# A change to a kernel

A Trainium2 kernel in raw Bass for eight cores. Each change is traced through the code before it is run; then its result is given, and at the end why.

## The inputs

From the reference program:

~~~python
kernel_name = 'mk_prb_d1_jaxref_2048_f94d7a'
def setup_inputs(seed: int = 0):
    np.random.seed(seed)
    _w = jnp.asarray
    def _L0_attn_setup():
        import jax, jax.numpy as jnp
        import numpy as np
        import math
        EMBED_DIM = 2048
        NUM_HEADS = 16
        HEAD_DIM = EMBED_DIM // NUM_HEADS
        ROPE_BASE = 10000.0
        def apply_rope(x):
            B, S, H, D = x.shape
            half = D // 2
            positions = jnp.arange(S, dtype=x.dtype)
            inv_freq = 1.0 / ROPE_BASE ** (jnp.arange(0, D, 2, dtype=x.dtype) / D)
            angles = positions[:, None] * inv_freq[None, :]
            sin = jnp.sin(angles)[None, :, None, :]
            cos = jnp.cos(angles)[None, :, None, :]
            x1, x2 = (x[..., :half], x[..., half:])
            return jnp.concatenate([x1 * cos - x2 * sin, x1 * sin + x2 * cos], axis=-1)
        key = jax.random.key(seed)
        ks = jax.random.split(key, 5)
        B, S, E = (2, 2048, EMBED_DIM)
        scale = 1.0 / math.sqrt(E)
        return {'x': jax.random.normal(ks[0], (B, S, E), dtype=jnp.float32), 'wq': jax.random.normal(ks[1], (E, E), dtype=jnp.float32) * scale, 'wk': jax.random.normal(ks[2], (E, E), dtype=jnp.float32) * scale, 'wv': jax.random.normal(ks[3], (E, E), dtype=jnp.float32) * scale, 'wo': jax.random.normal(ks[4], (E, E), dtype=jnp.float32) * scale}
    _L0_attn_in = _L0_attn_setup()
    def _L0_ffn_setup():
        import jax, jax.numpy as jnp
        import numpy as np
        B, S, D_IN, D_OUT = (4, 2048, 2048, 2048)
        EPS = 1e-10
        key = jax.random.key(seed)
        kx, kw, kb = jax.random.split(key, 3)
        x = jax.random.normal(kx, (B, S, D_IN), dtype=jnp.float32)
        weight = jax.random.normal(kw, (D_OUT, D_IN), dtype=jnp.float32) * 0.02
        bias = jax.random.normal(kb, (D_OUT,), dtype=jnp.float32) * 0.02
        return {'x': x, 'weight': weight, 'bias': bias}
    _L0_ffn_in = _L0_ffn_setup()
    _d = {
        "L0_attn_x": _L0_attn_in["x"],
        "L0_attn_wq": _L0_attn_in["wq"],
        "L0_attn_wk": _L0_attn_in["wk"],
        "L0_attn_wv": _L0_attn_in["wv"],
        "L0_attn_wo": _L0_attn_in["wo"],
        "L0_ffn_weight": _L0_ffn_in["weight"],
        "L0_ffn_bias": _L0_ffn_in["bias"],
    }
    _x0 = _d["L0_attn_x"]
    _d["L0_attn_x"] = jax.random.normal(jax.random.fold_in(jax.random.key(seed), 1), (8, 2048, 2048), dtype=_x0.dtype)
    del _x0
    return _d
~~~

## The kernel

This version passes the check below.

~~~python
import math
import numpy as np
import ml_dtypes
import concourse.bass as bass
import concourse.mybir as mybir
from concourse.bass_utils import run_bass_kernel_spmd
from contextlib import ExitStack
F32 = mybir.dt.float32
BF16 = mybir.dt.bfloat16
AF = mybir.ActivationFunctionType
ALU = mybir.AluOpType
AX = mybir.AxisListType
BF = ml_dtypes.bfloat16
E = 2048
S = 2048
H = 16
D = 128
NT = 16
CH = 4
NP = H // 2
INV_SQRT_D = 1.0 / math.sqrt(128.0)
LN_EPS = 1e-5
FFN_EPS = 1e-10
def make_ring():
    ring = []
    due = []
    for h in range(H):
        for c in range(CH):
            items = [("pair", h, c, j) for j in range(2 * c)]
            items += [("AB", h, c, 0), ("C", h, c, 0)]
            for it in items:
                ring.append(it)
                due = [(n - 1, x) for n, x in due]
                while due and due[0][0] == 0:
                    ring.append(due.pop(0)[1])
                if it[0] == "C":
                    due.append((3, ("RS", h, c, 0)))
    ring += [x for _, x in due]
    return ring
NET = 8
RING = make_ring()
R = len(RING)
IS_EXP = [k != "RS" for k, _, _, _ in RING]
EXP_OF = [sum(IS_EXP[:r]) for r in range(R)]
RING_OF_EXP = [r for r in range(R) if IS_EXP[r]]
NEXP = len(RING_OF_EXP)
POS = {RING[r]: r for r in range(R)}
FIRST_R = [min(r for r in range(R) if RING[r][1] == h) for h in range(H)]
def ring_pos(kind, h, c, j=0):
    return POS[(kind, h, c, j)]
MASK_DONE = {}
n_ = 0
for r_ in range(R):
    if RING[r_][0] == "AB":
        n_ += 2
        MASK_DONE[r_] = n_
    if RING[r_][0] == "C":
        n_ += 1
        MASK_DONE[r_] = n_
ADD_DONE = {}
FOLD_DONE = {}
DIAG_DONE = {}
n_ = 0
nd_ = 0
for r_ in range(R):
    k_, h_, c_, j_ = RING[r_]
    if k_ == "pair":
        if j_ == 0:
            ADD_DONE[r_] = n_ + 1
        else:
            n_ += 1
            ADD_DONE[r_] = n_
        if j_ == 2 * c_ - 1:
            n_ += 1
            FOLD_DONE[4 * h_ + c_] = n_
    if k_ == "AB" and c_:
        nd_ += 1
        DIAG_DONE[4 * h_ + c_] = nd_
UNITS = []
for c_ in range(CH):
    UNITS += [("K", 0, c_), ("Q", 0, c_), ("K", 1, c_), ("Q", 1, c_), ("V", 0, 2 * c_), ("V", 0, 2 * c_ + 1)]
NSTART = len(UNITS)
for g_ in range(1, NP):
    UNITS += [("V", g_, u) for u in range(8)]
    for h_ in (2 * g_, 2 * g_ + 1):
        UNITS += [("K", h_, c) for c in range(CH)] + [("Q", h_, c) for c in range(CH)]
QS_AT = NSTART + 24 * 3
UNITS.insert(QS_AT, ("QS", 0, 0))
NPROJ = len(UNITS)
UNITS += [("F", 0, m) for m in range(NT)]
UNIT_OF = {u: i for i, u in enumerate(UNITS)}
ROPES = [i for i, u in enumerate(UNITS) if u[0] in "KQ" and u[0] != "QS"]
ROPE_OF = {u: q for q, u in enumerate(ROPES)}
def last_unit_of_pair(kind, g):
    return max(i for i, u in enumerate(UNITS) if u[0] == kind and (u[1] == g if kind == "V" else u[1] // 2 == g))
FILL = [[] for _ in range(R)]
for g_ in range(NP):
    lo_ = FIRST_R[2 * g_]
    hi_ = FIRST_R[2 * g_ + 2] if g_ + 1 < NP else R
    if g_ + 1 < NP:
        first_ = min(i for i, u in enumerate(UNITS) if u[0] == "V" and u[1] == g_ + 1)
        units_ = list(range(first_, first_ + 24))
        if QS_AT == first_ - 1:
            units_ = [QS_AT] + units_
    else:
        lo_ += 8
        units_ = list(range(NPROJ, NPROJ + NT))
    steps_ = [(u, s) for u in units_ for s in range(1 if UNITS[u][0] == "QS" else 16)]
    n_it_ = hi_ - lo_
    for i_ in range(n_it_):
        a_ = len(steps_) * i_ // n_it_
        b_ = len(steps_) * (i_ + 1) // n_it_
        FILL[lo_ + i_] = steps_[a_:b_]
ENDS = [[u for u, s in f if s == (0 if UNITS[u][0] == "QS" else 15)] for f in FILL]
START = [("T", 0), ("T", 1), ("T", 2), ("T", 3)]
for c_ in range(CH):
    u_ = 6 * c_
    START += [("U", u_), ("U", u_ + 1)]
    for k_ in range(4):
        if c_ < 3:
            START.append(("T", 4 * c_ + 4 + k_))
        START.append(("U", u_ + 2 + k_))
NS = len(START)
def start_tile(k):
    return START[k][1] if 0 <= k < NS and START[k][0] == "T" else None
NQ = 32
QA_AT = {4 + 4 * k: k for k in range(NQ)}
QB_AT = {FIRST_R[6] + 26 + 5 * k: k for k in range(NQ)}
assert max(QA_AT) < FIRST_R[6] and max(QB_AT) < FIRST_R[14] - 8
P2_CB = [1, 1, 1, 1, 2, 2, 2, 2, 3, 3, 3, 3, 0, 0, 0, 0]
F_BUF = {0: 0, 1: 2, 2: 0, 3: 1}
O_BUF = {0: 2, 1: 1, 2: 2, 3: 0}
def build_nc():
    nc = bass.Bass("TRN2", target_bir_lowering=False)
    x_d = nc.dram_tensor("x", [S, E], F32, kind="ExternalInput").ap()
    wq_d = nc.dram_tensor("wq", [E, E], F32, kind="ExternalInput").ap()
    wk_d = nc.dram_tensor("wk", [E, E], F32, kind="ExternalInput").ap()
    wv_d = nc.dram_tensor("wv", [E, E], F32, kind="ExternalInput").ap()
    wo_d = nc.dram_tensor("wo", [E, E], F32, kind="ExternalInput").ap()
    wf_d = nc.dram_tensor("wf", [E, E], F32, kind="ExternalInput").ap()
    bias_d = nc.dram_tensor("fbias", [1, E], F32, kind="ExternalInput").ap()
    tab_d = nc.dram_tensor("tab", [128, 2 * S], F32, kind="ExternalInput").ap()
    tri_d = nc.dram_tensor("tri", [128, 128], BF16, kind="ExternalInput").ap()
    one_d = nc.dram_tensor("one", [128, 128], BF16, kind="ExternalInput").ap()
    idn_d = nc.dram_tensor("idn", [128, 128], BF16, kind="ExternalInput").ap()
    onf_d = nc.dram_tensor("onf", [128, 128], F32, kind="ExternalInput").ap()
    y_d = nc.dram_tensor("y", [S, E], F32, kind="ExternalOutput").ap()
    outT_d = nc.dram_tensor("outT_scr", [H, 128, S], BF16, kind="Internal").ap()
    wtT_d = nc.dram_tensor("wtT_scr", [NT, 128, E], BF16, kind="Internal").ap()
    yp_d = nc.dram_tensor("yp_scr", [NT, 128, 512], F32, kind="Internal").ap()
    ctx = ExitStack()
    def area(names_shapes):
        st = ExitStack()
        return st, [st.enter_context(nc.sbuf_tensor(n, s, d)) for n, s, d in names_shapes]
    with ctx:
        keep = lambda st: ctx.push(st.pop_all())
        st, (xnT, tri, one, idn, onf, epsv, bias3, accw, accr, scl, thr, nthr) = area([
            ("xnT", [128, NT * S], BF16), ("tri_s", [128, 128], BF16), ("one_s", [128, 128], BF16),
            ("idn_s", [128, 128], BF16), ("onf_s", [128, 128], F32), ("epsv", [128, 1], F32),
            ("bias3", [128, 1], F32), ("accw", [128, NQ], F32), ("accr", [128, 1], F32),
            ("scl", [128, 1], F32), ("thr", [128, 1], F32), ("nthr", [128, 1], F32)])
        keep(st)
        st, t = area([(f"mv{i}", [128, 2], F32) for i in range(4)] + [(f"rstd{i}", [128, 1], F32) for i in range(4)]
                     + [(f"nb{i}", [128, 1], F32) for i in range(4)] + [(f"st6{i}", [128, 24], F32) for i in range(2)])
        mv, rstd, nb, st6 = t[0:4], t[4:8], t[8:12], t[12:14]
        keep(st)
        st, (wk, wq, wv, v0) = area([("wk_s", [128, NT * 256], BF16), ("wq_s", [128, NT * 256], BF16),
                                     ("wv_s", [128, NT * 256], BF16), ("v0", [128, NT * 256], BF16)])
        st.close()
        st, (wb0, wb2) = area([("wb0", [128, NT * 512], BF16), ("wb2", [128, NT * 512], BF16)])
        keep(st)
        st, (tab,) = area([("tab_s", [128, 2 * S], F32)])
        st.close()
        st, (wb1,) = area([("wb1", [128, NT * 512], BF16)])
        keep(st)
        WB = [wb0, wb1, wb2]
        st, t = area([(f"{n}{i}", [128, S], BF16) for i in (1, 0, 2) for n in ("kT", "qT")] + [("v1", [128, NT * 256], BF16)])
        kT = [t[2], t[0], t[4]]
        qT = [t[3], t[1], t[5]]
        V = [v0, t[6]]
        st.close()
        st, OT = area([(f"ot{i}", [128, S], BF16) for i in range(8)])
        keep(st)
        st, t = area([(f"rr{i}", [128, 1024], BF16) for i in range(3)] + [(f"tt{i}", [128, 1024], BF16) for i in range(2)])
        RR, TT = t[0:3], t[3:5]
        st.close()
        st, t = area([("ot8", [128, S], BF16), ("ot9", [128, S], BF16), ("bs0", [128, 512], F32)])
        OT += t[0:2]
        bs0 = t[2]
        keep(st)
        st, t = area([(f"xst{i}", [128, E], F32) for i in range(4)] + [(f"xnn{i}", [128, E], BF16) for i in range(2)])
        XS, XN = t[0:4], t[4:6]
        st.close()
        att = ([(f"et{i}", [128, 1024], BF16) for i in range(NET)] + [("acc", [128, 1024], F32)]
               + [(f"accf{i}", [128, 512], BF16) for i in range(2)] + [(f"accd{i}", [128, 384], BF16) for i in range(2)]
               + [("lnr", [128, 512], F32)] + [(f"inv{i}", [128, 512], F32) for i in range(2)]
               + [(f"oT{i}", [128, S], BF16) for i in range(2)]
               + [(f"wst{i}", [128, 1024], F32) for i in range(2)] + [(f"qt{i}", [128, 1024], BF16) for i in range(2)]
               + [("wtT", [128, 1024], BF16)])
        st, t = area(att)
        ET, t = t[0:NET], t[NET:]
        acc, ACCF, ACCD, lnr, INV, oT, WST, QT, wtT = t[0], t[1:3], t[3:5], t[5], t[6:8], t[8:10], t[10:12], t[12:14], t[14]
        st.close()
        st, t = area([(f"ot{10 + i}", [128, S], BF16) for i in range(4)]
                     + [("bs1", [128, 512], F32), ("padb", [128, 7680 // 2 + (NET - 6) * 1024], BF16)]
                     + [(f"poT{i}", [128, S], BF16) for i in range(2)]
                     + [(f"xa{i}", [128, 512], F32) for i in range(4)] + [(f"ob{i}", [128, 512], F32) for i in range(3)])
        OT += t[0:4]
        BS, XA, OB = [bs0, t[4]], t[8:12], t[12:15]
        keep(st)
        pst = ExitStack()
        TP = [pst.enter_context(nc.psum_tensor(f"tp{i}", [128, 1024], BF16)) for i in range(4)]
        pst.close()
        SC = [ctx.enter_context(nc.psum_tensor(f"sc{i}", [128, 1024], F32)) for i in range(2)]
        PJ = [ctx.enter_context(nc.psum_tensor(f"pj{i}", [128, 512], F32)) for i in range(2)]
        PV = [ctx.enter_context(nc.psum_tensor(f"pv{i}", [128, 512], F32)) for i in range(2)]
        BANKS = [SC[0][:, 0:512], SC[0][:, 512:1024], SC[1][:, 0:512], SC[1][:, 512:1024],
                 PJ[0][:, :], PJ[1][:, :], PV[0][:, :], PV[1][:, :]]
        sem = lambda n: ctx.enter_context(nc.semaphore(n))
        pS, pP, pU, pT, p2F, p2O = [sem(n) for n in ("pS", "pP", "pU", "pT", "p2F", "p2O")]
        aE, aI, aU, aT, aR, aN, aQ = [sem(n) for n in ("aE", "aI", "aU", "aT", "aR", "aN", "aQ")]
        vM, vA, vD, vC, vX, vR, vN = [sem(n) for n in ("vM", "vA", "vD", "vC", "vX", "vR", "vN")]
        v0s, vSt, vAg, vNb, vT, vQs, vTh, vQ, v2 = [sem(n) for n in ("v0s", "vSt", "vAg", "vNb", "vT", "vQs", "vTh", "vQ", "v2")]
        gB = sem("gB")
        dX = [sem(f"dX{i}") for i in range(4)]
        dC, dTab = sem("dC"), sem("dTab")
        dWk, dWq, dWv = sem("dWk"), sem("dWq"), sem("dWv")
        dSo = [sem("dSo0"), sem("dSo1")]
        dWf = [sem("dWf0"), sem("dWf1")]
        dTw, dSw = sem("dTw"), sem("dSw")
        dWB = [sem(f"dWB{i}") for i in range(3)]
        dWO = [sem(f"dWO{i}") for i in range(3)]
        dXa = [sem(f"dXa{i}") for i in range(4)]
        dOb = [sem(f"dOb{i}") for i in range(3)]
        dOT = sem("dOT")
        dBs = [sem("dBs0"), sem("dBs1")]
        NCONST = 4 * 16
        def cols(t, off, n, width):
            return bass.AP(t, off, [[width, 128], [1, n]])
        with nc.Block("main") as block:
            @block.tensor
            def _(e):
                def transpose_tile(t):
                    if t == 0:
                        e.wait_ge(dC, NCONST)
                    e.wait_ge(aN, t + 1)
                    for hf in range(2):
                        if t >= 2:
                            e.wait_ge(aT if hf == 0 else vT, t - 1)
                        for b in range(8):
                            mm = e.transpose(TP[(2 * t + hf) % 4][:, b * 128:(b + 1) * 128],
                                             XN[t % 2][:, (8 * hf + b) * 128:(8 * hf + b + 1) * 128], idn[:, :])
                        mm.then_inc(pT, 1)
                def unit_step(u, s):
                    kind, a, c = UNITS[u]
                    bank = PJ[u % 2]
                    if s == 0:
                        if u >= 2 and u < NPROJ + 2:
                            e.wait_ge(aU, u - 1)
                        elif u >= 2:
                            e.wait_ge(v2, u - 1 - NPROJ)
                    if kind == "QS":
                        e.wait_ge(vQs, 1)
                        e.matmul(bank[:, 0:1], onf[:, :], accr[:, :], start=True, stop=True).then_inc(pU, 1)
                        return
                    if kind == "F":
                        if u == NPROJ and s == 0:
                            e.wait_ge(dWB[0], 16)
                        mm = e.matmul(bank[:, :], cols(xnT, s * S + c * 128, 128, NT * S),
                                      cols(WB[0], s * 512, 512, NT * 512), start=(s == 0), stop=(s == 15))
                    elif kind == "V":
                        if s == 0:
                            e.wait_ge(dWv, 16 * (a + 1))
                            if u < NSTART:
                                e.wait_ge(aT, 2 * c + 2)
                                e.wait_ge(vT, 2 * c + 2)
                        for k in (2 * s, 2 * s + 1):
                            tile, eb = 2 * c + k // 16, k % 16
                            mm = e.matmul(bank[:, (k // 16) * 256:(k // 16 + 1) * 256],
                                          cols(xnT, eb * S + tile * 128, 128, NT * S),
                                          cols(wv, eb * 256, 256, NT * 256), start=(eb == 0), stop=(eb == 15))
                    else:
                        if s == 0:
                            e.wait_ge(dWk if kind == "K" else dWq, 16 * (a // 2 + 1))
                            if u < NSTART:
                                e.wait_ge(aT, 4 * c + 4)
                                e.wait_ge(vT, 4 * c + 4)
                        w = wk if kind == "K" else wq
                        mm = e.matmul(bank[:, :], cols(w, s * 256 + (a % 2) * 128, 128, NT * 256),
                                      cols(xnT, s * S + c * 512, 512, NT * S), start=(s == 0), stop=(s == 15))
                    if s == 15:
                        mm.then_inc(pU, 1)
                def scores(r):
                    kind, h, c, j = RING[r]
                    sc = SC[r % 2]
                    if r >= 2:
                        e.wait_ge(aE, r - 1)
                    if kind == "RS":
                        ci = 4 * h + c
                        rab = ring_pos("AB", h, c)
                        ab = ET[EXP_OF[rab] % NET]
                        cc = ET[EXP_OF[ring_pos("C", h, c)] % NET]
                        e.wait_ge(vM, MASK_DONE[ring_pos("C", h, c)])
                        if c:
                            e.wait_ge(vA, FOLD_DONE[ci])
                            e.wait_ge(vD, DIAG_DONE[ci])
                            e.matmul(sc[:, 0:512], one[:, :], ACCF[ci % 2][:, :], start=True, stop=False)
                            e.matmul(sc[:, 128:512], one[:, :], ACCD[ci % 2][:, :], start=False, stop=False)
                            e.matmul(sc[:, 0:128], one[:, :], ab[:, 0:128], start=False, stop=False)
                        else:
                            e.matmul(sc[:, 0:512], one[:, :], ab[:, 0:512], start=True, stop=False)
                            e.matmul(sc[:, 128:512], one[:, :], ab[:, 512:896], start=False, stop=False)
                        e.matmul(sc[:, 384:512], one[:, :], ab[:, 896:1024], start=False, stop=False)
                        e.matmul(sc[:, 256:512], one[:, :], cc[:, 0:256], start=False, stop=True).then_inc(pS, 1)
                        return
                    k_, q_ = kT[h % 3], qT[h % 3]
                    e.wait_ge(vR, ROPE_OF[UNIT_OF[("Q", h, c)]] + 1)
                    kt = lambda i: k_[:, i * 128:(i + 1) * 128]
                    q0 = c * 512
                    if kind == "pair":
                        e.matmul(sc[:, 0:512], kt(2 * j), q_[:, q0:q0 + 512], start=True, stop=True)
                        e.matmul(sc[:, 512:1024], kt(2 * j + 1), q_[:, q0:q0 + 512], start=True, stop=True).then_inc(pS, 1)
                    elif kind == "AB":
                        e.matmul(sc[:, 0:512], kt(4 * c), q_[:, q0:q0 + 512], start=True, stop=True)
                        e.matmul(sc[:, 512:896], kt(4 * c + 1), q_[:, q0 + 128:q0 + 512], start=True, stop=True)
                        e.matmul(sc[:, 896:1024], kt(4 * c + 3), q_[:, q0 + 384:q0 + 512], start=True, stop=True).then_inc(pS, 1)
                    else:
                        e.matmul(sc[:, 0:256], kt(4 * c + 2), q_[:, q0 + 256:q0 + 512], start=True, stop=True).then_inc(pS, 1)
                def values(r):
                    kind, h, c, j = RING[r]
                    ci = 4 * h + c
                    pv = PV[ci % 2]
                    et = ET[EXP_OF[r] % NET]
                    first = kind == "pair" and j == 0 or kind == "AB" and c == 0
                    if first:
                        if ci >= 2:
                            e.wait_ge(vN, ci - 1)
                        e.wait_ge(aU, last_unit_of_pair("V", h // 2) + 1)
                    e.wait_ge(aE, r + 1)
                    if kind in ("AB", "C"):
                        e.wait_ge(vM, MASK_DONE[r])
                    v = lambda i: cols(V[(h // 2) % 2], i * 256 + (h % 2) * 128, 128, NT * 256)
                    if kind == "pair":
                        e.matmul(pv[:, :], v(2 * j), et[:, 0:512], start=first, stop=False)
                        e.matmul(pv[:, :], v(2 * j + 1), et[:, 512:1024], start=False, stop=False).then_inc(pP, 1)
                    elif kind == "AB":
                        e.matmul(pv[:, :], v(4 * c), et[:, 0:512], start=first, stop=False)
                        e.matmul(pv[:, 128:512], v(4 * c + 1), et[:, 512:896], start=False, stop=False)
                        e.matmul(pv[:, 384:512], v(4 * c + 3), et[:, 896:1024], start=False, stop=False).then_inc(pP, 1)
                    else:
                        e.matmul(pv[:, 256:512], v(4 * c + 2), et[:, 0:256], start=False, stop=True).then_inc(pP, 1)
                for ev, x in START:
                    if ev == "T":
                        transpose_tile(x)
                    else:
                        for s in range(16):
                            unit_step(x, s)
                scores(0)
                scores(1)
                for i in range(R):
                    if i + 2 < R:
                        scores(i + 2)
                    if i and IS_EXP[i - 1]:
                        values(i - 1)
                    for u, s in FILL[i]:
                        unit_step(u, s)
                def ffn_group(n):
                    cb = P2_CB[n]
                    if n % 4 == 0:
                        e.wait_ge(dWB[F_BUF[cb]], {1: 16, 2: 32, 3: 16}[cb])
                    for t in range(4):
                        b = (n % 2) * 4 + t
                        tt = (n % 4) * 4 + t
                        if n == 0:
                            e.wait_ge(aE, R)
                        elif n == 1:
                            if t < 2:
                                e.wait_ge(v2, NT)
                            else:
                                e.wait_ge(vN, 4 * H)
                        else:
                            e.wait_ge(v2, NT + 4 * (n - 2) + t + 1)
                        for s in range(16):
                            mm = e.matmul(BANKS[b], cols(xnT, s * S + tt * 128, 128, NT * S),
                                          cols(WB[F_BUF[cb]], s * 512, 512, NT * 512), start=(s == 0), stop=False)
                    mm.then_inc(p2F, 1)
                def out_group(n):
                    cb = P2_CB[n]
                    if n == 0:
                        e.wait_ge(dOT, 14 * 16)
                    if n % 4 == 0:
                        e.wait_ge(dWO[O_BUF[cb]], {1: 16, 2: 16, 3: 16, 0: 32}[cb])
                    for t in range(4):
                        b = (n % 2) * 4 + t
                        tt = (n % 4) * 4 + t
                        if cb == 0:
                            e.wait_ge(v2, NT + 4 * (n - 2) + t + 1)
                        for hh in range(H):
                            src = OT[hh] if hh < 14 else oT[hh % 2]
                            mm = e.matmul(BANKS[b], src[:, tt * 128:(tt + 1) * 128],
                                          cols(WB[O_BUF[cb]], hh * 512, 512, NT * 512),
                                          start=(cb == 0 and hh == 0), stop=(hh == H - 1))
                        mm.then_inc(p2O, 1)
                ffn_group(0)
                for n in range(1, 12):
                    ffn_group(n)
                    out_group(n - 1)
                for n in range(11, 16):
                    out_group(n)
            @block.scalar
            def _(e):
                def rstd_of(t):
                    e.wait_ge(vAg, t + 1)
                    if t == 0:
                        e.wait_ge(v0s, 2)
                    if t >= 4:
                        e.wait_ge(aN, t - 3)
                    e.activation(out=rstd[t % 4][:, :], in_=mv[t % 4][:, 1:2], func=AF.Ln,
                                 bias=epsv[:, :]).then_inc(aR, 1)
                    e.wait_ge(aR, 2 * t + 1)
                    e.activation(out=rstd[t % 4][:, :], in_=rstd[t % 4][:, :], func=AF.Exp,
                                 scale=-0.5).then_inc(aR, 1)
                def normalize(t):
                    e.wait_ge(vNb, t + 1)
                    e.wait_ge(aR, 2 * t + 2)
                    if t >= 2:
                        e.wait_ge(pT, 2 * (t - 2) + 2)
                    e.activation(out=XN[t % 2][:, :], in_=XS[t % 4][:, :], func=AF.Identity,
                                 scale=rstd[t % 4][:, :], bias=nb[t % 4][:, :]).then_inc(aN, 1)
                def evac_first_half(t):
                    e.wait_ge(pT, 2 * t + 1)
                    e.activation(out=bass.AP(xnT, t * 128, [[NT * S, 128], [S, 8], [1, 128]]),
                                 in_=TP[(2 * t) % 4][:, :], func=AF.Copy).then_inc(aT, 1)
                def evac_unit(u):
                    kind, a, c = UNITS[u]
                    e.wait_ge(pU, u + 1)
                    if kind == "QS":
                        e.activation(out=scl[:, :], in_=PJ[u % 2][:, 0:1], func=AF.Copy,
                                     scale=1.0 / float(E * E)).then_inc(aU, 1)
                    elif kind == "V":
                        if a >= 2:
                            e.wait_ge(pP, EXP_OF[ring_pos("C", 2 * (a - 2) + 1, 3)] + 1)
                        e.activation(out=cols(V[a % 2], 2 * c * 256, 512, NT * 256), in_=PJ[u % 2][:, :],
                                     func=AF.Copy).then_inc(aU, 1)
                    else:
                        q = ROPE_OF[u]
                        if q >= 3:
                            e.wait_ge(vX, q - 2)
                        e.activation(out=RR[q % 3][:, 0:512], in_=PJ[u % 2][:, :], func=AF.Copy).then_inc(aU, 1)
                def exps(r):
                    kind, h, c, j = RING[r]
                    sc = SC[r % 2]
                    if kind == "RS":
                        ci = 4 * h + c
                        e.wait_ge(pS, r + 1)
                        if ci:
                            e.wait_ge(aI, ci)
                        e.activation(out=lnr[:, :], in_=sc[:, 0:512], func=AF.Ln).then_inc(aE, 1)
                        e.wait_ge(aE, r + 1)
                        if ci >= 2:
                            e.wait_ge(vN, ci - 1)
                        e.activation(out=INV[ci % 2][:, :], in_=lnr[:, :], func=AF.Exp, scale=-1.0).then_inc(aI, 1)
                        return
                    x = EXP_OF[r]
                    if x >= NET:
                        rp = RING_OF_EXP[x - NET]
                        kp, hp, cp, jp = RING[rp]
                        e.wait_ge(pP, x - NET + 1)
                        if kp == "pair":
                            e.wait_ge(vA, ADD_DONE[rp])
                        else:
                            e.wait_ge(pS, ring_pos("RS", hp, cp) + 1)
                            if kp == "AB" and cp:
                                e.wait_ge(vD, DIAG_DONE[4 * hp + cp])
                    e.wait_ge(pS, r + 1)
                    n = 256 if kind == "C" else 1024
                    e.activation(out=ET[x % NET][:, 0:n], in_=sc[:, 0:n], func=AF.Exp, scale=INV_SQRT_D,
                                 bias=bias3[:, :]).then_inc(aE, 1)
                def magnitudes(k):
                    e.wait_ge(dWf[k % 2], 16 * (k // 2 + 1))
                    if k:
                        e.wait_ge(aQ, k)
                    e.activation(out=QT[0][:, :], in_=WST[k % 2][:, :], func=AF.Abs,
                                 accum_out=accw[:, k:k + 1]).then_inc(aQ, 1)
                for k in range(-4, NS):
                    if k >= 0:
                        ev, x = START[k]
                        if ev == "T":
                            evac_first_half(x)
                        else:
                            evac_unit(x)
                    t = start_tile(k + 2)
                    if t is not None:
                        normalize(t)
                    t = start_tile(k + 3)
                    if t is not None:
                        rstd_of(t)
                exps(0)
                exps(1)
                for i in range(R):
                    if i + 2 < R:
                        exps(i + 2)
                    for u in ENDS[i]:
                        if u < NPROJ:
                            evac_unit(u)
                    if i in QA_AT:
                        magnitudes(QA_AT[i])
                e.wait_ge(pS, R)
                e.wait_ge(pP, NEXP)
                e.wait_ge(vN, 4 * H)
                e.dma_start(out=BS[1][:, :], in_=bass.AP(bias_d.tensor, 512, [[0, 128], [1, 512]])).then_inc(dBs[1], 16)
                for hh in range(4, 14):
                    if hh == 4:
                        e.wait_ge(dSo[0], 7 * 16)
                        e.wait_ge(dSo[1], 7 * 16)
                    e.dma_start(out=OT[OT_ORDER[hh]][:, :],
                                in_=bass.AP(outT_d.tensor, OT_ORDER[hh] * 128 * S, [[S, 128], [1, S]])).then_inc(dOT, 16)
                for n in range(4 * NT):
                    cb, tt = P2_CB[n // 4], (n % 16)
                    a = NT + n
                    e.wait_ge(v2, a + 1)
                    e.dma_start(out=bass.AP(y_d.tensor, tt * 128 * E + cb * 512, [[E, 128], [1, 512]]),
                                in_=OB[a % 3][:, :]).then_inc(dOb[a % 3], 16)
                for b in range(3):
                    e.wait_ge(dOb[b], 16 * len([a for a in range(5 * NT) if a % 3 == b]))
            @block.vector
            def _(e):
                def stats(t):
                    e.wait_ge(dX[t % 4], 16 * (t // 4 + 1))
                    if t >= 2:
                        e.wait_ge(vAg, t - 1)
                    for j in range(4):
                        bn = e.bn_stats(st6[t % 2][:, 6 * j:6 * j + 6], XS[t % 4][:, 512 * j:512 * (j + 1)])
                    bn.then_inc(vSt, 1)
                    e.wait_ge(vSt, t + 1)
                    if t >= 4:
                        e.wait_ge(vNb, t - 3)
                        e.wait_ge(aR, 2 * (t - 4) + 2)
                    e.bn_aggr(mv[t % 4][:, :], st6[t % 2][:, :]).then_inc(vAg, 1)
                def mean_term(t):
                    e.wait_ge(aR, 2 * t + 2)
                    e.wait_ge(vAg, t + 1)
                    if t >= 4:
                        e.wait_ge(aN, t - 3)
                    e.tensor_scalar(out=nb[t % 4][:, :], in0=mv[t % 4][:, 0:1], scalar1=rstd[t % 4][:, :],
                                    scalar2=-1.0, op0=ALU.mult, op1=ALU.mult).then_inc(vNb, 1)
                def evac_second_half(t):
                    e.wait_ge(pT, 2 * t + 2)
                    e.tensor_copy(bass.AP(xnT, 8 * S + t * 128, [[NT * S, 128], [S, 8], [1, 128]]),
                                  bass.AP(TP[(2 * t + 1) % 4], 0, [[1024, 128], [128, 8], [1, 128]])).then_inc(vT, 1)
                def rotate(u):
                    kind, h, c = UNITS[u]
                    q = ROPE_OF[u]
                    rr, tt = RR[q % 3], TT[q % 2]
                    e.wait_ge(aU, u + 1)
                    e.tensor_copy(rr[0:64, 512:1024], rr[64:128, 0:512]).then_inc(vC, 1)
                    e.tensor_copy(rr[64:128, 512:1024], rr[0:64, 0:512]).then_inc(vC, 1)
                    if q == 0:
                        e.wait_ge(dTab, 16)
                    if q >= 2:
                        e.wait_ge(vR, q - 1)
                    e.wait_ge(vC, 2 * q + 2)
                    e.tensor_tensor(out=tt[:, :], in0=rr[:, :], in1=tab[:, c * 1024:(c + 1) * 1024],
                                    op=ALU.mult).then_inc(vX, 1)
                    if h >= 3 and c == 0:
                        e.wait_ge(pS, ring_pos("C", h - 3, 3) + 1)
                    e.wait_ge(vX, q + 1)
                    dst = kT[h % 3] if kind == "K" else qT[h % 3]
                    e.tensor_tensor(out=dst[:, c * 512:(c + 1) * 512], in0=tt[:, 0:512], in1=tt[:, 512:1024],
                                    op=ALU.add).then_inc(vR, 1)
                def after_exp(r):
                    kind, h, c, j = RING[r]
                    ci = 4 * h + c
                    et = ET[EXP_OF[r] % NET]
                    e.wait_ge(aE, r + 1)
                    if kind == "pair" and j > 0:
                        n = ADD_DONE[r]
                        prev = ET[EXP_OF[ring_pos("pair", h, c, 0)] % NET] if j == 1 else acc
                        if n > 1:
                            e.wait_ge(vA, n - 1)
                        e.tensor_tensor(out=acc[:, :], in0=prev[:, :], in1=et[:, :], op=ALU.add).then_inc(vA, 1)
                        if j == 2 * c - 1:
                            e.wait_ge(vA, n)
                            if ci >= 2:
                                e.wait_ge(pS, ring_pos("RS", (ci - 2) // 4, (ci - 2) % 4) + 1)
                            e.tensor_tensor(out=ACCF[ci % 2][:, :], in0=acc[:, 0:512], in1=acc[:, 512:1024],
                                            op=ALU.add).then_inc(vA, 1)
                    elif kind == "AB":
                        tri2 = bass.AP(tri, 0, [[128, 128], [0, 2], [1, 128]])
                        blk = bass.AP(et, 0, [[1024, 128], [512, 2], [1, 128]])
                        e.tensor_tensor(out=blk, in0=blk, in1=tri2, op=ALU.mult).then_inc(vM, 1)
                        e.tensor_tensor(out=et[:, 896:1024], in0=et[:, 896:1024], in1=tri[:, :], op=ALU.mult).then_inc(vM, 1)
                        if c:
                            e.wait_ge(vM, MASK_DONE[r])
                            if ci >= 2:
                                e.wait_ge(pS, ring_pos("RS", (ci - 2) // 4, (ci - 2) % 4) + 1)
                            e.tensor_tensor(out=ACCD[ci % 2][:, :], in0=et[:, 128:512], in1=et[:, 512:896],
                                            op=ALU.add).then_inc(vD, 1)
                    elif kind == "C":
                        e.tensor_tensor(out=et[:, 0:128], in0=et[:, 0:128], in1=tri[:, :], op=ALU.mult).then_inc(vM, 1)
                def normalize_out(r):
                    _, h, c, _ = RING[r]
                    ci = 4 * h + c
                    e.wait_ge(pP, EXP_OF[ring_pos("C", h, c)] + 1)
                    e.wait_ge(aI, ci + 1)
                    if h >= 2 and c == 0:
                        e.wait_ge(dSo[h % 2], 16 * (h // 2))
                    e.tensor_tensor(out=oT[h % 2][:, c * 512:(c + 1) * 512], in0=PV[ci % 2][:, :],
                                    in1=INV[ci % 2][:, :], op=ALU.mult).then_inc(vN, 1)
                def ternary(k):
                    if k == 0:
                        e.wait_ge(aU, QS_AT + 1)
                        e.tensor_scalar(out=thr[:, :], in0=scl[:, :], scalar1=0.5, scalar2=0.5 * FFN_EPS,
                                        op0=ALU.mult, op1=ALU.add).then_inc(vTh, 1)
                        e.wait_ge(vTh, 1)
                        e.tensor_scalar(out=nthr[:, :], in0=thr[:, :], scalar1=-1.0, scalar2=None,
                                        op0=ALU.mult).then_inc(vTh, 1)
                        e.wait_ge(vTh, 2)
                    e.wait_ge(dWf[k % 2], 16 * ((NQ + k) // 2 + 1))
                    if k:
                        e.wait_ge(dTw, 16 * k)
                        e.wait_ge(vQ, 3 * k)
                    e.tensor_scalar(out=QT[0][:, :], in0=WST[k % 2][:, :], scalar1=thr[:, :], scalar2=scl[:, :],
                                    op0=ALU.is_gt, op1=ALU.mult).then_inc(vQ, 1)
                    e.tensor_scalar(out=QT[1][:, :], in0=WST[k % 2][:, :], scalar1=nthr[:, :], scalar2=scl[:, :],
                                    op0=ALU.is_lt, op1=ALU.mult).then_inc(vQ, 1)
                    e.wait_ge(vQ, 3 * k + 2)
                    e.tensor_tensor(out=QT[0][:, :], in0=QT[0][:, :], in1=QT[1][:, :], op=ALU.subtract).then_inc(vQ, 1)
                def out_tile(a):
                    if a < NT:
                        e.wait_ge(pU, NPROJ + a + 1)
                        bank = PJ[(NPROJ + a) % 2][:, :]
                    else:
                        n = a - NT
                        e.wait_ge(p2O, n + 1)
                        bank = BANKS[((n // 4) % 2) * 4 + n % 4]
                    if a < 4 * NT:
                        e.wait_ge(gB, a + 1)
                    else:
                        e.wait_ge(dXa[a % 4], 16 * (a // 4 + 1))
                    if a >= 3:
                        e.wait_ge(dOb[a % 3], 16 * (a // 3))
                    e.tensor_tensor(out=OB[a % 3][:, :], in0=bank, in1=XA[a % 4][:, :], op=ALU.add).then_inc(v2, 1)
                e.memset(epsv[:, :], LN_EPS).then_inc(v0s, 1)
                e.memset(bias3[:, :], -3.0).then_inc(v0s, 1)
                for k in range(-4, NS):
                    if k >= 0:
                        ev, x = START[k]
                        if ev == "T":
                            evac_second_half(x)
                        elif UNITS[x][0] in ("K", "Q"):
                            rotate(x)
                    t = start_tile(k + 3)
                    if t is not None:
                        mean_term(t)
                    t = start_tile(k + 4)
                    if t is not None:
                        stats(t)
                after_exp(0)
                for i in range(R):
                    if i + 1 < R:
                        if IS_EXP[i + 1]:
                            after_exp(i + 1)
                        else:
                            normalize_out(i + 1)
                    for u in ENDS[i - 1] if i else []:
                        if UNITS[u][0] in ("K", "Q"):
                            rotate(u)
                        elif UNITS[u][0] == "F":
                            out_tile(UNITS[u][2])
                    if i == max(QA_AT) + 2:
                        e.wait_ge(aQ, NQ)
                        e.tensor_reduce(out=accr[:, :], in_=accw[:, :], axis=AX.X, op=ALU.add).then_inc(vQs, 1)
                    if i in QB_AT:
                        ternary(QB_AT[i])
                for u in ENDS[R - 1]:
                    out_tile(UNITS[u][2])
                for n in range(4 * NT):
                    out_tile(NT + n)
            @block.gpsimd
            def _(e):
                def load_w(t, d, g, s):
                    e.dma_start(out=t[:, :], in_=bass.AP(d.tensor, g * 256, [[E, 128], [E * 128, NT], [1, 256]])).then_inc(s, 16)
                def load_wo(cb, buf):
                    e.dma_start(out=WB[buf][:, :],
                                in_=bass.AP(wo_d.tensor, cb * 512, [[E, 128], [E * 128, NT], [1, 512]])).then_inc(dWO[buf], 16)
                def add_bias(a):
                    cb = 0 if a < NT else P2_CB[(a - NT) // 4]
                    if a % NT == 0:
                        e.wait_ge(dBs[cb % 2], 16 * (cb // 2 + 1))
                    e.wait_ge(dXa[a % 4], 16 * (a // 4 + 1))
                    e.tensor_tensor(out=XA[a % 4][:, :], in0=XA[a % 4][:, :], in1=BS[cb % 2][:, :], op=ALU.add).then_inc(gB, 1)
                e.wait_ge(dX[2], 16)
                load_w(wk, wk_d, 0, dWk)
                load_w(wq, wq_d, 0, dWq)
                load_w(wv, wv_d, 0, dWv)
                for g in range(1, NP):
                    if g == 1:
                        e.wait_ge(pU, NSTART)
                    else:
                        e.wait_ge(pU, last_unit_of_pair("V", g - 1) + 1)
                    load_w(wv, wv_d, g, dWv)
                    e.wait_ge(pU, last_unit_of_pair("K", g - 1) + 1)
                    load_w(wk, wk_d, g, dWk)
                    e.wait_ge(pU, last_unit_of_pair("Q", g - 1) + 1)
                    load_w(wq, wq_d, g, dWq)
                e.wait_ge(vX, len(ROPES))
                load_wo(1, 1)
                for a in range(4 * NT):
                    add_bias(a)
                    if a == NT + 11:
                        e.wait_ge(p2F, 4)
                        load_wo(2, 2)
                    if a == 2 * NT + 11:
                        e.wait_ge(p2F, 8)
                        load_wo(3, 0)
                    if a == 3 * NT + 3:
                        e.wait_ge(p2O, 2 * NT)
                        load_wo(0, 2)
            @block.sync
            def _(e):
                def load_wf(k):
                    kk = k % NQ
                    if k == 0:
                        e.wait_ge(aN, NT)
                        e.wait_ge(pT, 2 * NT)
                    if k >= 2 and k - 2 < NQ:
                        e.wait_ge(aQ, k - 1)
                    elif k >= 2:
                        e.wait_ge(vQ, 3 * (k - 2 - NQ) + 2)
                    e.dma_start(out=WST[k % 2][:, :],
                                in_=bass.AP(wf_d.tensor, (kk // 2) * 128 * E + (kk % 2) * 1024, [[E, 128], [1, 1024]])
                                ).then_inc(dWf[k % 2], 16)
                def load_wt(cb, buf):
                    e.dma_start(out=WB[buf][:, :],
                                in_=bass.AP(wtT_d.tensor, cb * 512, [[E, 128], [E * 128, NT], [1, 512]])).then_inc(dWB[buf], 16)
                def load_xa(a):
                    if a >= 4:
                        e.wait_ge(v2, a - 3)
                    n = a - NT
                    if a < NT:
                        src = bass.AP(x_d.tensor, a * 128 * E, [[E, 128], [1, 512]])
                    elif P2_CB[n // 4] > 0:
                        src = bass.AP(x_d.tensor, (n % 16) * 128 * E + P2_CB[n // 4] * 512, [[E, 128], [1, 512]])
                    else:
                        if n == 3 * NT:
                            for b in range(3):
                                e.wait_ge(dOb[b], 16 * len([m for m in range(NT) if m % 3 == b]))
                        src = bass.AP(yp_d.tensor, (n % 16) * 128 * 512, [[512, 128], [1, 512]])
                    e.dma_start(out=XA[a % 4][:, :], in_=src).then_inc(dXa[a % 4], 16)
                def load_bias(cb):
                    e.dma_start(out=BS[cb % 2][:, :], in_=bass.AP(bias_d.tensor, cb * 512, [[0, 128], [1, 512]])).then_inc(dBs[cb % 2], 16)
                for t, d in ((idn, idn_d), (tri, tri_d), (one, one_d), (onf, onf_d)):
                    e.dma_start(out=t[:, :], in_=d).then_inc(dC, 16)
                for t in range(NT):
                    if t >= 4:
                        e.wait_ge(aN, t - 3)
                    e.dma_start(out=XS[t % 4][:, :], in_=bass.AP(x_d.tensor, t * 128 * E, [[E, 128], [1, E]])).then_inc(dX[t % 4], 16)
                    if t == 3:
                        e.dma_start(out=tab[:, :], in_=tab_d).then_inc(dTab, 16)
                load_wf(0)
                load_wf(1)
                nload = 2
                for i in range(R):
                    if i in QA_AT:
                        load_wf(nload)
                        nload += 1
                    k = QB_AT.get(i - 1)
                    if k is not None:
                        e.wait_ge(vQ, 3 * k + 3)
                        if k:
                            e.wait_ge(dSw, 16 * k)
                        e.dma_start_transpose(bass.AP(wtT, 0, [[1024, 128], [128, 8], [1, 128]]), QT[0][:, :]).then_inc(dTw, 16)
                        if nload < 2 * NQ:
                            load_wf(nload)
                            nload += 1
                    k = QB_AT.get(i - 2)
                    if k is not None:
                        e.wait_ge(dTw, 16 * (k + 1))
                        e.dma_start(out=bass.AP(wtT_d.tensor, (8 * (k % 2)) * 128 * E + (k // 2) * 128,
                                                [[E, 128], [128 * E, 8], [1, 128]]),
                                    in_=bass.AP(wtT, 0, [[1024, 128], [128, 8], [1, 128]])).then_inc(dSw, 16)
                    if RING[i][0] == "RS" and RING[i][2] == 3 and RING[i][1] < 14:
                        h = RING[i][1]
                        e.wait_ge(vN, 4 * h + 4)
                        e.dma_start(out=bass.AP(outT_d.tensor, h * 128 * S, [[S, 128], [1, S]]), in_=oT[h % 2][:, :]).then_inc(dSo[h % 2], 16)
                    if i == FIRST_R[14]:
                        e.wait_ge(dSw, 16 * NQ)
                        e.wait_ge(pU, NPROJ)
                        load_wt(0, 0)
                        e.wait_ge(vQ, 3 * NQ)
                        e.wait_ge(dTw, 16 * NQ)
                        e.wait_ge(vR, len(ROPES))
                        load_bias(0)
                        for a in range(4):
                            load_xa(a)
                    if i == FIRST_R[14] + 6:
                        e.wait_ge(pP, EXP_OF[ring_pos("C", 13, 3)] + 1)
                        load_wt(1, 2)
                        e.wait_ge(pS, ring_pos("C", 13, 3) + 1)
                        e.wait_ge(vR, len(ROPES))
                        e.wait_ge(dSo[0], 16 * 5)
                        e.wait_ge(dSo[1], 16 * 5)
                        for hh in range(4):
                            e.dma_start(out=OT[OT_ORDER[hh]][:, :],
                                        in_=bass.AP(outT_d.tensor, OT_ORDER[hh] * 128 * S, [[S, 128], [1, S]])).then_inc(dOT, 16)
                    for u in ENDS[i - 1] if i else []:
                        if UNITS[u][0] == "F":
                            m = UNITS[u][2]
                            e.wait_ge(v2, m + 1)
                            e.dma_start(out=bass.AP(yp_d.tensor, m * 128 * 512, [[512, 128], [1, 512]]),
                                        in_=OB[m % 3][:, :]).then_inc(dOb[m % 3], 16)
                            load_xa(m + 4)
                for u in ENDS[R - 1]:
                    m = UNITS[u][2]
                    e.wait_ge(v2, m + 1)
                    e.dma_start(out=bass.AP(yp_d.tensor, m * 128 * 512, [[512, 128], [1, 512]]),
                                in_=OB[m % 3][:, :]).then_inc(dOb[m % 3], 16)
                    load_xa(m + 4)
                e.wait_ge(pU, NPROJ + NT)
                load_wt(2, 0)
                for a in range(NT + 4, 5 * NT):
                    load_xa(a)
                    if a == 2 * NT - 1:
                        e.wait_ge(gB, NT)
                        load_bias(2)
                    if a == 2 * NT + 3:
                        e.wait_ge(p2O, NT)
                        load_wt(3, 1)
                        e.wait_ge(gB, 2 * NT)
                        load_bias(3)
                for b in range(3):
                    e.wait_ge(dOb[b], 16 * len([a for a in range(5 * NT) if a % 3 == b]))
    return nc
OT_ORDER = [0, 1, 8, 9, 2, 3, 4, 5, 6, 7, 10, 11, 12, 13]
def _consts():
    pos = np.arange(S, dtype=np.float64)
    invf = 1.0 / (10000.0 ** (np.arange(0, D, 2, dtype=np.float64) / D))
    ang = invf[:, None] * pos[None, :]
    cos = np.cos(ang).astype(np.float32)
    sin = np.sin(ang).astype(np.float32)
    c2 = np.concatenate([cos, cos], axis=0).reshape(128, CH, 1, 512)
    s2 = np.concatenate([-sin, sin], axis=0).reshape(128, CH, 1, 512)
    tab = np.ascontiguousarray(np.concatenate([c2, s2], axis=2).reshape(128, 2 * S))
    tri = np.triu(np.ones((128, 128), np.float32)).astype(BF)
    one = np.ones((128, 128), BF)
    idn = np.eye(128, dtype=np.float32).astype(BF)
    onf = np.ones((128, 128), np.float32)
    return tab, tri, one, idn, onf
def kernel(L0_attn_x, L0_attn_wq, L0_attn_wk, L0_attn_wv, L0_attn_wo,
           L0_ffn_weight, L0_ffn_bias):
    x = np.ascontiguousarray(np.asarray(L0_attn_x, dtype=np.float32))
    wq = np.ascontiguousarray(np.asarray(L0_attn_wq, dtype=np.float32))
    wk = np.ascontiguousarray(np.asarray(L0_attn_wk, dtype=np.float32))
    wv = np.ascontiguousarray(np.asarray(L0_attn_wv, dtype=np.float32))
    wo = np.ascontiguousarray(np.asarray(L0_attn_wo, dtype=np.float32))
    wf = np.ascontiguousarray(np.asarray(L0_ffn_weight, dtype=np.float32))
    fb = np.ascontiguousarray(np.asarray(L0_ffn_bias, dtype=np.float32)).reshape(1, E)
    tab, tri, one, idn, onf = _consts()
    nc = build_nc()
    in_maps = []
    for b in range(8):
        in_maps.append({
            "x": x[b], "wq": wq, "wk": wk, "wv": wv, "wo": wo, "wf": wf,
            "fbias": fb, "tab": tab, "tri": tri, "one": one, "idn": idn, "onf": onf,
        })
    res = run_bass_kernel_spmd(nc, in_maps, core_ids=list(range(8)))
    out = np.stack([np.asarray(r["y"], dtype=np.float32) for r in res.results], axis=0)
    return out
~~~

## The check

Each version is built for the chip and then run in the instruction-level simulator with its race detector on. The run must end, and the outputs must be finite and agree with the reference within bounds. A version can fail by a data race, a semaphore race, a deadlock, NaN or inf, wrong values, a read of memory that it has not written, or a refusal by the build. The simulator fills memory that was never written with NaN and refuses most reads of bytes that still belong to an earlier tile.

## Change 1, to the kernel above

~~~diff
--- before.py
+++ after.py
@@ -219,11 +219,12 @@
         sem = lambda n: ctx.enter_context(nc.semaphore(n))
         pS, pP, pU, pT, p2F, p2O = [sem(n) for n in ("pS", "pP", "pU", "pT", "p2F", "p2O")]
         aE, aI, aU, aT, aR, aN, aQ = [sem(n) for n in ("aE", "aI", "aU", "aT", "aR", "aN", "aQ")]
-        vM, vA, vD, vC, vX, vR, vN = [sem(n) for n in ("vM", "vA", "vD", "vC", "vX", "vR", "vN")]
+        vM, vA, vD, vX, vR, vN = [sem(n) for n in ("vM", "vA", "vD", "vX", "vR", "vN")]
         v0s, vSt, vAg, vNb, vT, vQs, vTh, vQ, v2 = [sem(n) for n in ("v0s", "vSt", "vAg", "vNb", "vT", "vQs", "vTh", "vQ", "v2")]
         gB = sem("gB")
         dX = [sem(f"dX{i}") for i in range(4)]
         dC, dTab = sem("dC"), sem("dTab")
+        dHs = [sem(f"dHs{i}") for i in range(3)]
         dWk, dWq, dWv = sem("dWk"), sem("dWq"), sem("dWv")
         dSo = [sem("dSo0"), sem("dSo1")]
         dWf = [sem("dWf0"), sem("dWf1")]
@@ -553,13 +554,11 @@
                     q = ROPE_OF[u]
                     rr, tt = RR[q % 3], TT[q % 2]
                     e.wait_ge(aU, u + 1)
-                    e.tensor_copy(rr[0:64, 512:1024], rr[64:128, 0:512]).then_inc(vC, 1)
-                    e.tensor_copy(rr[64:128, 512:1024], rr[0:64, 0:512]).then_inc(vC, 1)
                     if q == 0:
                         e.wait_ge(dTab, 16)
                     if q >= 2:
                         e.wait_ge(vR, q - 1)
-                    e.wait_ge(vC, 2 * q + 2)
+                    e.wait_ge(dHs[q % 3], 32 * (q // 3 + 1))
                     e.tensor_tensor(out=tt[:, :], in0=rr[:, :], in1=tab[:, c * 1024:(c + 1) * 1024],
                                     op=ALU.mult).then_inc(vX, 1)
                     if h >= 3 and c == 0:
@@ -750,6 +749,12 @@
                     e.dma_start(out=XA[a % 4][:, :], in_=src).then_inc(dXa[a % 4], 16)
                 def load_bias(cb):
                     e.dma_start(out=BS[cb % 2][:, :], in_=bass.AP(bias_d.tensor, cb * 512, [[0, 128], [1, 512]])).then_inc(dBs[cb % 2], 16)
+                def swap_halves(u):
+                    q = ROPE_OF[u]
+                    rr = RR[q % 3]
+                    e.wait_ge(aU, u + 1)
+                    e.dma_start(out=rr[0:64, 512:1024], in_=rr[64:128, 0:512]).then_inc(dHs[q % 3], 16)
+                    e.dma_start(out=rr[64:128, 512:1024], in_=rr[0:64, 0:512]).then_inc(dHs[q % 3], 16)
                 for t, d in ((idn, idn_d), (tri, tri_d), (one, one_d), (onf, onf_d)):
                     e.dma_start(out=t[:, :], in_=d).then_inc(dC, 16)
                 for t in range(NT):
@@ -758,10 +763,16 @@
                     e.dma_start(out=XS[t % 4][:, :], in_=bass.AP(x_d.tensor, t * 128 * E, [[E, 128], [1, E]])).then_inc(dX[t % 4], 16)
                     if t == 3:
                         e.dma_start(out=tab[:, :], in_=tab_d).then_inc(dTab, 16)
+                for u in range(NSTART):
+                    if UNITS[u][0] in ("K", "Q"):
+                        swap_halves(u)
                 load_wf(0)
                 load_wf(1)
                 nload = 2
                 for i in range(R):
+                    for u in ENDS[i - 1] if i else []:
+                        if UNITS[u][0] in ("K", "Q"):
+                            swap_halves(u)
                     if i in QA_AT:
                         load_wf(nload)
                         nload += 1
~~~

### Trace

1. The diff, hunk by hunk.
 - Semaphore list: `vC` is removed, and `dHs` (three semaphores) is added.
 - `rotate(u)` on the vector queue: the two `tensor_copy` half swaps into `rr[.., 512:1024]` are removed. `e.wait_ge(vC, 2 * q + 2)` becomes `e.wait_ge(dHs[q % 3], 32 * (q // 3 + 1))`.
 - Sync: a new `swap_halves(u)` waits `aU >= u + 1`, then issues two SBUF-to-SBUF DMAs within `RR[q % 3]`, each adding 16 to `dHs[q % 3]`.
 - Sync start: a loop over `range(NSTART)` calls `swap_halves` for K and Q units, after the x load loop and before `load_wf(0)`.
 - Sync main loop: at the top of trip `i`, `swap_halves` runs for K and Q units of `ENDS[i - 1]`.

2. Names and operands. `vC` appeared only in the removed lines, so no wait on it is left behind. Each DMA moves 64 partitions by 512 bf16 between disjoint parts of one tile, with dtype unchanged and the last dim contiguous. SBUF on both sides is legal, and nothing touches PSUM. No tile is added, so space is unchanged. Three more semaphores are added and one removed; the named ones number well below 256.

3. Counting on `dHs`. For q=0 the wait is `dHs[0] >= 32`, and two DMAs of 16 make 32. For q=3 it is 64, for q=4 `dHs[1] >= 64`. Can a mix of q=0 and q=3 increments meet the first wait early? `swap_halves` for q=3 follows `aU >= 4`, and `evac_unit(3)` waits `e.wait_ge(vX, q - 2)`, that is `vX >= 1`. That increment comes after rotate 0 has passed its `dHs` wait. Use of one slot is therefore serial and the count is exact. The Trainium skill's DMA page says only the full increment means all data landed, and 32 is the full sum of both.

4. Overwrite of `RR` and read of the swapped halves. The multiply reads `rr[:, :]` after `dHs`, so both DMAs have then finished reading columns 0:512 and writing 512:1024. The next ScalarE write of that slot, q+3, waits for `vX >= q + 1`, which follows that multiply. The next swap waits for that later `aU`. No race is visible here.

5. Where the swaps stand on sync at the start. Sync issues x loads t=0..15, with `if t >= 4: e.wait_ge(aN, t - 3)`, and only then runs the swap loop. Load 9 needs `aN >= 6`, load 11 needs 8, load 15 needs 12. Question: can `aN` reach 12 before any swap has been issued?

6. START by index: T0..T3 at 0..3, U0 at 4, U1 at 5, T4 at 6, U2 at 7, T5 at 8, U3 at 9, T6 at 10, U4 at 11, T7 at 12, U5 at 13, and so on. UNITS 0..3 are K0, Q0, K1, Q1, so q is 0..3.

7. Vector by hand. Trip k runs START[k], then `mean_term` of the tile at k+3, then `stats` of the tile at k+4.
 - k=-4..-1: stats for T0..T3, and mean terms for T0..T2 at k=-3..-1.
 - k=0: second half of T0, mean term T3 (index 3); index 4 is a unit.
 - k=1: second half of T1; indices 4 and 5 are units.
 - k=2: second half of T2; index 5 is a unit, index 6 gives `stats(4)`.
 - k=3: second half of T3, `mean_term(4)`; index 7 is a unit.
 - k=4: `rotate(0)`. It waits `aU >= 1`, `dTab >= 16`, then `dHs[0] >= 32`. Only after it would the trip reach `stats(5)` (index 8).
 `stats(4)` needs `dX[0] >= 32`, from load 4, which waits only `aN >= 1`, so vector does reach k=4. `dTab` is issued after load 3, so it is met.

8. Scalar by hand. Trip k runs START[k], then normalize of k+2, then `rstd_of` of k+3.
 - k=3: first half of T3, then `rstd_of(4)` (index 6).
 - k=4: `evac_unit(0)`, making `aU` 1, then `normalize(4)`, making `aN` 5.
 - k=5: `evac_unit(1)`, then `rstd_of(5)` (index 8), whose first line is `e.wait_ge(vAg, t + 1)`, that is `vAg >= 6`.
 `vAg` is 5 after `stats(4)`. The sixth increment is in `stats(5)`, behind `rotate(0)` on the vector queue. Scalar stops with `aN` = 5.

9. Sync by hand. Loads 4..8 need `aN` 1..5 and are issued. Load 9 waits `aN >= 6`. `normalize(5)` is the sixth increment, and it lies after `rstd_of(5)` on scalar. Sync therefore never leaves the x load loop, and `swap_halves(0)` is never issued.

10. The cycle. Vector in `rotate(0)` waits for `dHs[0]`, incremented only by sync in `swap_halves`. Sync at load 9 waits for `aN >= 6`, incremented only by scalar. Scalar in `rstd_of(5)` waits for `vAg >= 6`, incremented only by vector after `rotate(0)`. Every queue runs its stream in order, so no timing frees it. In the earlier form `rotate(0)` needed nothing from sync beyond `dTab`, which was already issued.

11. Could another engine break it? TensorE, even if it runs ahead to later units, increments only `pT` and `pU` here, and does not supply `dHs`, `aN` or `vAg`. GpSimd issues weight loads after `dX[2] >= 16` and then waits for `pU >= NSTART`. Neither helps.

12. The main loop, briefly. Swaps for `ENDS[i - 1]` stand at the top of sync trip `i`, ahead of the `vQ`, `vN` and `FIRST_R[14]` waits of that trip. "QS" is not in ("K","Q"), so `ROPE_OF` is not indexed with it. At `FIRST_R[14]` the last swap is issued before `e.wait_ge(vR, len(ROPES))`. No second cycle appears in this look.

13. Weighing. The operands are legal, and the `dHs` counts and `RR` hazards close. The placement of the starting swaps behind all sixteen x loads gives a three-queue circular wait on every schedule, met during the first phase, before any rotated data is consumed. The forecast is a deadlock, with vector at the `dHs[0]` wait, scalar at `vAg >= 6` and sync at `aN >= 6`.

Verdict before the run: it deadlocks (chance of passing: 2 in 100).

### Result

The version deadlocked.

~~~text
DeadlockException: Deadlock detected!
simulate(): machine quiescent with 5 timeline(s) still parked — deadlock:
  Core 0: ACT waits for DVE, DVE waits for SP, SP waits for ACT.
  Core 0: ACT is stuck at I-10086 (EventSemaphore, just before kernel.py:419): vAg (Sem121) is 5 and must be >= 6. DVE I-12781 (BNStatsAggregate, kernel.py:540) would add 1, but comes 13 instructions after I-12768, where DVE is stuck; 10 more instructions would add to it.
  Core 0: DVE is stuck at I-12768 (EventSemaphore, just before kernel.py:562): dHs0 (Sem135) is 0 and must be >= 32. SP I-15798 (DMACopy, kernel.py:756) would add 16, but comes 15 instructions after I-15783, where SP is stuck; 85 more instructions would add to it.
  Core 0: SP is stuck at I-15783 (EventSemaphore, just before kernel.py:763): aN (Sem111) is 5 and must be >= 6. ACT I-10096 (Activation, kernel.py:429) would add 1, but comes 10 instructions after I-10086, where ACT is stuck; 10 more instructions would add to it.
  Core 0: PL is stuck at I-15580 (EventSemaphore, just before kernel.py:682): pU (Sem102) is 3 and must be >= 24. PE I-233 (Matmult, kernel.py:290) would add 1, but comes 38 instructions after I-195, where PE is stuck; 205 more instructions would add to it.
  Core 0: PE is stuck at I-195 (EventSemaphore, just before kernel.py:252): aN (Sem111) is 5 and must be >= 6. ACT I-10096 (Activation, kernel.py:429) would add 1, but comes 10 instructions after I-10086, where ACT is stuck; 10 more instructions would add to it.
~~~

## Trying a fix

Steps 7 to 10 found this: DVE needs `dHs0` at 32 (it is 0), SP needs `aN` at 6 and ACT needs `vAg` at 6 (both are 5). Sync must interleave starting swaps with x loads in `START` order; that keeps the swaps on its queue.

~~~diff
--- before.py
+++ after.py
@@ -758,5 +758,10 @@
                 for t, d in ((idn, idn_d), (tri, tri_d), (one, one_d), (onf, onf_d)):
                     e.dma_start(out=t[:, :], in_=d).then_inc(dC, 16)
-                for t in range(NT):
+                for k in range(-6, NS):
+                    if k >= 0 and START[k][0] == "U" and UNITS[START[k][1]][0] in ("K", "Q"):
+                        swap_halves(START[k][1])
+                    t = start_tile(k + 6)
+                    if t is None:
+                        continue
                     if t >= 4:
                         e.wait_ge(aN, t - 3)
@@ -764,7 +769,4 @@
                     if t == 3:
                         e.dma_start(out=tab[:, :], in_=tab_d).then_inc(dTab, 16)
-                for u in range(NSTART):
-                    if UNITS[u][0] in ("K", "Q"):
-                        swap_halves(u)
                 load_wf(0)
                 load_wf(1)
~~~

Swap k follows the `evac_unit` at the head of scalar trip k, and the stats needed before it come from vector trips up to k-2. Their loads were issued by sync trip k-4 and their swaps by trip k-2, so every wait points backwards. Load 9 now follows `swap_halves(3)`. Counts and space stay the same. The remaining risk is a hidden main-loop cycle; there, sync trips before i need only vector trips before i. That makes a pass likely. Chance of passing: 90 in 100.

The patched version passed the check.

The run confirms that the circular wait is gone and that every K and Q unit's swap can stay on sync; the patched version was not run on a chip. The patch cures the fault. It gives up some load-ahead: load 6 now stands behind `swap_halves(0)` and its `aU` wait. "Sync must interleave" is too strong: GpSimd could issue the starting swaps before `e.wait_ge(pU, NSTART)`. No run tested the lookahead of 6 against others.

## Why change 1 failed

The deciding rule comes from the code: each queue meets its waits in program order, so an increment counts as reachable only if every earlier wait on its queue can be met without the waiter getting past its own wait. Before the change, the half swaps and their `vC` increments stood on the vector queue just ahead of the wait on them, so they needed no progress from sync. A chip would hang too; the Trainium skill's debugging page names unsatisfiable semaphore waits as a cause of hangs.

The trace in hindsight. The forecast was right, and steps 5 to 10 decided it. Step 2's removal of `vC` leaves no dangling wait, as the build reaching simulation agrees. Step 12 closed the doubt about a second cycle in the main loop only as "in this look"; the patched version runs those swaps at the same place and ends. Steps 3 and 4, on the `dHs` counts and the `RR` hazards, were not tested by the failing run, which issued no swap at all. The patched version keeps the DMA swaps and their counts for all K and Q units, and it passed with the race detector on.

To carry over. When work moves from a consuming engine to another queue, walk that queue's earlier waits at the new issue point, and check whether any of them needs progress that the consumer makes only after the wait it gained.
